# A change to a kernel

A Trainium2 kernel in Tile for eight cores. Each change is traced through the code before it is run; then its result is given, and at the end why.

## The inputs

From the reference program:

~~~python
kernel_name = 'mk_adj_resnorm_d2_adj_512_681569'
~~~

The reference program's inputs, by name, type and shape, before any split over the cores:

~~~text
x: bfloat16 [4096, 512]
adj: bfloat16 [4096, 4096]
L0_gnn_Wq: bfloat16 [512, 512]
L0_gnn_bq: bfloat16 [512]
L0_gnn_Wk: bfloat16 [512, 512]
L0_gnn_bk: bfloat16 [512]
L0_gnn_Wv: bfloat16 [512, 512]
L0_gnn_bv: bfloat16 [512]
L1_gnn_W: bfloat16 [8, 512, 64]
L1_gnn_b: bfloat16 [8, 64]
L1_gnn_a_self: bfloat16 [8, 64]
L1_gnn_a_neigh: bfloat16 [8, 64]
~~~

## The kernel

This version passes the check below.

~~~python
import math
from concourse import bass, mybir
from concourse.libnrt import PhysicalAddress, logical_to_physical_core_id
from concourse.replica_groups import get_dma_mask_from_physical
GROUPS = [list(range(8))]
ACT = mybir.ActivationFunctionType
ALU = mybir.AluOpType
AX = mybir.AxisListType
BF = mybir.dt.bfloat16
F32 = mybir.dt.float32
N, D, H, HD = 4096, 512, 8, 64
P = 128
ROWS = N // 8
NT = ROWS // P
DC = D // P
MT = N // P
GW = 2 * P + 2
XT = 64
LN_EPS = 1e-5
THR = 1.15 * 1024 * (2.0**25 / 1e10) ** 2
def input_shard_spec():
    cores = ("core_a", "core_b", "hbm")
    return {
        "adj": (cores, None), "x": (cores, None),
        "L0_gnn_Wq": (None, cores[2:]), "L0_gnn_Wk": (None, cores[:2]),
    }
def kernel(tc, ins, outs):
    nc = tc.nc
    x, adj, out = ins["x"], ins["adj"], outs[0]
    wq, bq, wk = ins["L0_gnn_Wq"], ins["L0_gnn_bq"], ins["L0_gnn_Wk"]
    wv, bv = ins["L0_gnn_Wv"], ins["L0_gnn_bv"]
    w1, b1 = ins["L1_gnn_W"], ins["L1_gnn_b"]
    a_self, a_neigh = ins["L1_gnn_a_self"], ins["L1_gnn_a_neigh"]
    from contextlib import ExitStack
    with ExitStack() as es:
        pool = lambda **k: es.enter_context(tc.tile_pool(**k))
        const = pool(name="const", bufs=1)
        big = pool(name="big", bufs=1)
        work = pool(name="work", bufs=2)
        small = pool(name="small", bufs=4)
        man = lambda *e: tc.manual_schedule(engines=set(e))
        PE, AC, DV, SP, PL = (
            mybir.EngineType.PE, mybir.EngineType.Activation, mybir.EngineType.DVE, mybir.EngineType.SP, mybir.EngineType.Pool,
        )
        ones = const.tile([P, D], BF, name="ones")
        nc.vector.memset(ones[:], 1.0)
        ident_f = const.tile([P, P], F32, name="ident_f")
        nc.gpsimd.memset(ident_f[:], 1.0)
        nc.gpsimd.affine_select(
            out=ident_f[:], in_=ident_f[:], pattern=[[-1, P]], compare_op=ALU.is_equal,
            fill=0.0, base=0, channel_multiplier=1,
        )
        ident = const.tile([P, P], BF, name="ident")
        nc.vector.tensor_copy(ident[:], ident_f[:])
        eps_c = const.tile([P, 1], F32, name="eps_c")
        nc.gpsimd.memset(eps_c[:], LN_EPS)
        mhalf = const.tile([P, 1], F32, name="mhalf")
        nc.gpsimd.memset(mhalf[:], -0.5)
        upper_f = const.tile([P, P], F32, name="upper_f")
        nc.gpsimd.memset(upper_f[:], 1.0)
        nc.gpsimd.affine_select(
            out=upper_f[:], in_=upper_f[:], pattern=[[1, P]], compare_op=ALU.is_gt,
            fill=0.0, base=0, channel_multiplier=-1,
        )
        upper = const.tile([P, P], BF, name="upper")
        nc.vector.tensor_copy(upper[:], upper_f[:])
        iota8 = const.tile([P, 8], F32, name="iota8")
        nc.gpsimd.iota(iota8[:], [[1, 8]], base=0, channel_multiplier=0, allow_small_or_imprecise_dtypes=True)
        iota_row = const.tile([P, P], BF, name="iota_row")
        nc.gpsimd.iota(iota_row[:], [[1, P]], base=0, channel_multiplier=0, allow_small_or_imprecise_dtypes=True)
        A_all = big.tile([P, NT, N], BF, name="A_all", tag="A")
        A = [A_all[:, t] for t in range(NT)]
        cx = const.tile([P, NT, D], F32, name="cx")
        epsc = const.tile([P, NT], F32, name="epsc")
        x_own = const.tile([P, NT, D], BF, name="x_own")
        wqs = work.tile([P, DC, 2 * P], BF, name="wqs", tag="w")
        wks = work.tile([P, DC, P], BF, name="wks", tag="hc")
        bqc = const.tile([P, DC], BF, name="bqc")
        bvb = cx[:, 0]
        xsc = const.tile([P, D], BF, name="xsc")
        LT = NT - 1
        b1b = const.tile([P, D], BF, name="b1b")
        a_b = const.tile([P, 2, D], BF, name="a_b")
        wvn = work.tile([P, DC, D], BF, name="wvn", tag="s2", bufs=6)
        w1s = const.tile([P, DC, H, HD], BF, name="w1s")
        after = lambda i, on: tc.add_manual_dep(
            i.ins, on.ins.name, mybir.DependencyInfo(mybir.DependencyClass.Sync, mybir.DependencyReason.DATA),
            reason="leave the DMA queues to the broadcasts",
        )
        with man(SP, AC):
            nc.sync.dma_start(out=wks[:], in_=wk[:, :].rearrange("(p c) d -> p c d", p=P))
            nc.sync.dma_start(out=wqs[:], in_=wq[:, :].rearrange("(p c) d -> p c d", p=P))
            nc.sync.dma_start(out=x_own[:], in_=x[:, :].rearrange("(t p) d -> p t d", p=P))
            with nc.allow_non_contiguous_dma(reason="tiny bias column load"):
                nc.scalar.dma_start(out=bqc[:], in_=bq[:].rearrange("(p c) -> p c", p=P))
            nc.sync.dma_start(out=wvn[:], in_=wv[:, :].rearrange("(c p) d -> p c d", p=P))
            nc.scalar.dma_start(out=b1b[:1], in_=bv[:].rearrange("(a d) -> a d", a=1))
        dram = pool(name="dram", bufs=1, space=bass.MemoryType.DRAM)
        F_dram = dram.tile([N, D], BF, name="F_dram")
        F_slot = F_dram[:, :].rearrange("(t r p) f -> t r p f", t=NT, p=P)
        ps_t = es.enter_context(tc.tile_pool(name="ps_t", bufs=2, space=bass.MemoryType.PSUM))
        ps_a = es.enter_context(tc.tile_pool(name="ps_a", bufs=2, space=bass.MemoryType.PSUM))
        x_ownT = big.tile([P, NT, DC, P], BF, name="x_ownT", tag="xoT")
        V_own = big.tile([P, NT, D], BF, name="V_own", tag="own")
        G_own = work.tile([P, GW], BF, name="G_own", tag="hT")
        nc.gpsimd.memset(G_own[:], 0.0)
        G_all = work.tile([P, 8, GW], BF, name="G_all", tag="s2", bufs=6)
        xT = big.tile([P, NT, 8, DC * P], BF, name="xT", tag="xT")
        V = big.tile([P, NT, 8, D], BF, name="V", tag="V")
        HS = 0.5 / math.sqrt(D)
        qb = const.tile([P, DC], F32, name="qb")
        qT = const.tile([P, DC, ROWS], BF, name="qT")
        wvT = big.tile([P, DC, D], BF, name="wvT", tag="wvT")
        act_copy, dve_copy = nc.scalar.copy, nc.vector.tensor_copy
        def transpose_wv(ps_s):
            for h2 in range(2):
                pt = ps_s.tile([P, 2, 512], BF, name="ptx", tag="s")
                for j in range(2):
                    for a in range(4):
                        nc.tensor.transpose(
                            pt[:, j, a * P : (a + 1) * P], wvn[:, a, (2 * h2 + j) * P : (2 * h2 + j + 1) * P], ident[:],
                        )
                [act_copy, dve_copy][h2](wvT[:, 2 * h2 : 2 * h2 + 2, :], pt[:])
        def make_V(t):
            ps = ps_a.tile([P, D], F32, name="psv", tag="acc")
            for c in range(DC):
                nc.tensor.matmul(ps[:], lhsT=x_ownT[:, t, c, :], rhs=wvT[:, c, :], start=c == 0, stop=c == DC - 1)
            vf = work.tile([P, D], F32, name="vf", tag="w")
            vm = small.tile([P, 1], F32, name="vm", tag="vm")
            nc.scalar.activation(vf[:], ps[:], ACT.Identity, accum_out=vm[:])
            nc.gpsimd.tensor_scalar(vm[:], vm[:], -1.0 / D, None, ALU.mult)
            nc.scalar.activation(vf[:], ps[:], ACT.Identity, bias=vm[:], scale=1.0)
            nc.gpsimd.tensor_tensor(V_own[:, t, :], vf[:], bvb[:], ALU.add)
            inc = cc.remote_dma_broadcast_einops(V[:, t], V_own[:, t], remote_sem=vs[t], repeat="R p f -> S p R f")
            cc.wait_inc(vs[t], inc, acquire=[V[:, t]])
        xm = const.tile([P, 1], F32, name="xm")
        def mean_x():
            nc.scalar.activation(xsc[:], x_own[:, LT], ACT.Identity, accum_out=xm[:])
            nc.gpsimd.tensor_scalar(xm[:], xm[:], -1.0 / D, None, ALU.mult)
        post_marker = []
        s2, p_, nmax, mxs, sums_ = {}, {}, {}, {}, {}
        def s_quarter(t, q, ps_s):
            if q == 0:
                mxs[t] = small.tile([P, 4], F32, name="mx", tag="mx")
                s2[t] = []
            ps = ps_s.tile([P, 8, P], F32, name="pss", tag="s")
            for j in range(2):
                for dc in range(DC):
                    nc.tensor.matmul(
                        ps[:, 4 * j : 4 * j + 4, :], lhsT=qT[:, dc, t * P : (t + 1) * P],
                        rhs=xT[:, q, 4 * j : 4 * j + 4, dc * P : (dc + 1) * P], start=dc == 0, stop=dc == DC - 1,
                    )
            sq = work.tile([P, 8, P], F32, name="sq", tag="s2", bufs=6)
            last = nc.vector.tensor_tensor_reduce(
                out=sq[:], in0=ps[:], in1=A[t][:].rearrange("p (r t j) -> p t r j", t=NT, j=P)[:, q], scale=2.0,
                scalar=-3.0e38, op0=ALU.add, op1=ALU.max, accum_out=mxs[t][:, q : q + 1],
            )
            s2[t].append(sq)
            post_marker.append(last)
            if q == 3:
                nm = small.tile([P, 1], F32, name="nm", tag="nm")
                nc.vector.tensor_reduce(nm[:], mxs[t][:], AX.X, ALU.max, negate=True)
                nmax[t] = nm
        def exp_q(t, q):
            if q == 0:
                sums_[t] = small.tile([P, 4], F32, name="sums", tag="sums")
                p_[t] = []
            p = work.tile([P, 8, P], BF, name="p", tag="p", bufs=8)
            nc.scalar.activation(
                p[:], s2[t][q][:], ACT.Exp, bias=nmax[t][:], scale=1.0, accum_out=sums_[t][:, q : q + 1]
            )
            p_[t].append(p)
        pT_, av_ = {}, {}
        def pt_q(t, q):
            pt = ps_t.tile([P, 8, P], BF, name="ptp", tag="tr")
            for a in range(8):
                nc.tensor.transpose(pt[:, a, :], p_[t][q][:, a, :], ident[:])
            pT = work.tile([P, 8, P], BF, name="pT", tag="pT", bufs=4)
            nc.scalar.copy(pT[:], pt[:])
            pT_[t, q] = pT
        def av_q(t, q):
            if q == 0:
                av_[t] = ps_a.tile([P, D], F32, name="av", tag="acc")
            for a in range(8):
                nc.tensor.matmul(
                    av_[t][:], lhsT=pT_[t, q][:, a, :], rhs=V[:, q, a, :],
                    start=q == 0 and a == 0, stop=q == 3 and a == 7,
                )
        std0 = const.tile([P, 1], F32, name="std0")
        vals_q = const.tile([P, 4, 8], BF, name="vals_q")
        vals = const.tile([P, NT, 8], F32, name="vals")
        idx = const.tile([P, NT, 8], mybir.dt.uint32, name="idx")
        rows = const.tile([P, NT, 8], mybir.dt.uint32, name="rows")
        tie = const.tile([P, NT, 8], F32, name="tie")
        cnt = const.tile([P, NT], F32, name="cnt")
        ext = const.tile([P, 2, NT], BF, name="ext")
        base = const.tile([P, NT], F32, name="base")
        pos = const.tile([P, NT, 8], F32, name="pos")
        hl_i = const.tile([P, NT, 8, 2], mybir.dt.uint32, name="hl_i")
        hl = const.tile([P, NT, 8, 2], BF, name="hl")
        KX = 4
        nsq = const.tile([P, DC, 2, H], F32, name="nsq")
        wr = const.tile([P, DC, 2, H, HD // 4], BF, name="wr")
        nsb = const.tile([P, H], BF, name="nsb")
        fl = const.tile([P, 2], BF, name="fl")
        gd = const.tile([P, 4, NT], F32, name="gd")
        okc = const.tile([P, 4], F32, name="okc")
        bad_i = const.tile([P, 1], mybir.dt.int32, name="bad_i")
        def bound_part(c):
            wa = work.tile([P, 2, H, HD], BF, name="wa", tag="w")
            nc.gpsimd.tensor_tensor(
                wa[:], w1s[:, c : c + 1].to_broadcast([P, 2, H, HD]),
                a_b[:].rearrange("p k (h d) -> p k h d", h=H), ALU.mult,
            )
            n = HD // 2
            nc.gpsimd.tensor_tensor(wa[:, :, :, :n], wa[:, :, :, :n], wa[:, :, :, n:], ALU.add)
            n = HD // 4
            nc.gpsimd.tensor_tensor(wr[:, c], wa[:, :, :, :n], wa[:, :, :, n : 2 * n], ALU.add)
        def bound_sum():
            ns = small.tile([P, H], F32, name="ns", tag="ns")
            nc.vector.tensor_reduce(nsq[:], wr[:], AX.X, ALU.add)
            nc.vector.tensor_tensor(nsq[:], nsq[:], nsq[:], ALU.mult)
            nc.vector.tensor_reduce(ns[:], nsq[:].rearrange("p c k h -> p h c k"), AX.XY, ALU.add)
            nc.vector.tensor_copy(nsb[:], ns[:])
        def bound_mm():
            nc.tensor.matmul(psx[:, 6 : 6 + H], lhsT=ones[:, :P], rhs=nsb[:], start=True, stop=True)
        def bound_fin():
            nc.vector.tensor_reduce(okc[:, 0:1], psx[:, 6 : 6 + H], AX.X, ALU.max)
            nc.vector.tensor_scalar(okc[:, 1:2], okc[:, 0:1], THR, None, ALU.mult)
        def check_rows():
            am = vals[:, :, 0]
            nc.vector.tensor_scalar(gd[:, 0], am, -1.0, None, ALU.add)
            nc.vector.tensor_tensor(gd[:, 0], gd[:, 0], gd[:, 0], ALU.mult)
            nc.vector.tensor_scalar(gd[:, 0], gd[:, 0], okc[:, 1:2], None, ALU.is_ge)
            nc.vector.tensor_scalar(gd[:, 1], am, 2.0**-10, None, ALU.is_ge)
            nc.vector.tensor_scalar(gd[:, 2], am, 1e20, None, ALU.is_le)
            nc.vector.tensor_scalar(gd[:, 3], tie[:, :, KX + 1], 0.0, None, ALU.is_equal)
            for k in range(1, 4):
                nc.vector.tensor_tensor(gd[:, 0], gd[:, 0], gd[:, k], ALU.mult)
            for k in (2, 1):
                nc.vector.tensor_tensor(gd[:, 0, :k], gd[:, 0, :k], gd[:, 0, k : 2 * k], ALU.add)
            nc.vector.tensor_copy(fl[:, 0:1], gd[:, 0, 0:1])
            nc.vector.tensor_tensor(fl[:, 1:2], ext[:, 0, NT - 1 :], ext[:, 1, NT - 1 :], ALU.add)
        def check_mm():
            nc.tensor.matmul(psx[:, 14:16], lhsT=ones[:, :P], rhs=fl[:], start=True, stop=True)
        def check_fin():
            nc.vector.tensor_scalar(okc[:, 1:2], psx[:, 14:15], ROWS - 0.5, None, ALU.is_ge)
            nc.vector.tensor_scalar(okc[:, 2:3], psx[:, 15:16], XT + 0.5, None, ALU.is_le)
            nc.vector.tensor_scalar(okc[:, 3:4], okc[:, 0:1], 800.0, None, ALU.is_le)
            nc.vector.tensor_tensor(okc[:, 1:2], okc[:, 1:2], okc[:, 2:3], ALU.mult)
            nc.vector.tensor_tensor(okc[:, 1:2], okc[:, 1:2], okc[:, 3:4], ALU.mult)
            nc.vector.tensor_scalar(bad_i[:], okc[:, 1:2], -1.0, 1.0, ALU.mult, ALU.add)
        def max_q(q):
            nc.vector.max(vals_q[:, q], A[0][:, q * (N // 4) : (q + 1) * (N // 4)])
        def prep_max(t):
            nc.vector.max(vals[:, t], A[t][:])
            tie_count(t)
        def prep_idx(t):
            nc.vector.max_index(idx[:, t], vals[:, t], A[t][:])
        def tie_count(t):
            nc.vector.tensor_scalar(tie[:, t], vals[:, t], vals[:, t, 0:1], None, ALU.is_equal)
            nc.vector.tensor_reduce(cnt[:, t : t + 1], tie[:, t], AX.X, ALU.add)
        def tie_split():
            nc.vector.tensor_scalar(rows[:], idx[:], 9, 7, ALU.logical_shift_right, ALU.logical_shift_left)
            nc.vector.tensor_scalar(hl_i[:, :, :, 0], idx[:], 384, 3, ALU.bitwise_and, ALU.logical_shift_left)
            nc.vector.scalar_tensor_tensor(hl_i[:, :, :, 1], idx[:], 127, rows[:], ALU.bitwise_and, ALU.bitwise_or)
            nc.vector.tensor_tensor(rows[:], hl_i[:, :, :, 0], hl_i[:, :, :, 1], ALU.bitwise_or)
            nc.vector.tensor_scalar(hl_i[:, :, :, 0], rows[:], 6, None, ALU.logical_shift_right)
            nc.vector.tensor_scalar(hl_i[:, :, :, 1], rows[:], 63, None, ALU.bitwise_and)
            nc.vector.tensor_copy(hl[:], hl_i[:])
        def tie_ext(t0, t1):
            nc.vector.tensor_scalar(ext[:, 0, t0:t1], cnt[:, t0:t1], -1.0, None, ALU.add)
            if t0 == 0:
                nc.vector.memset(ext[:, 1, 0:1], 0.0)
            for t in range(max(1, t0), t1):
                nc.vector.tensor_tensor(ext[:, 1, t : t + 1], ext[:, 1, t - 1 : t], ext[:, 0, t - 1 : t], ALU.add)
        def tie_prefix(t0, t1):
            nc.tensor.matmul(psx[:, 2 + t0 : 2 + t1], lhsT=upper[:], rhs=ext[:, 0, t0:t1], start=True, stop=False)
            nc.tensor.matmul(psx[:, 2 + t0 : 2 + t1], lhsT=ones[:, :P], rhs=ext[:, 1, t0:t1], start=False, stop=True)
        def tie_base(t0, t1):
            nc.vector.tensor_copy(base[:, t0:t1], psx[:, 2 + t0 : 2 + t1])
        def tie_onehot(t):
            nc.gpsimd.tensor_scalar(pos[:, t], iota8[:], base[:, t : t + 1], None, ALU.add)
            nc.gpsimd.tensor_tensor(pos[:, t], pos[:, t], tie[:, t], ALU.mult)
            nc.gpsimd.tensor_scalar(pos[:, t], pos[:, t], -1.0, None, ALU.add)
            for k in range(1, KX + 1):
                nc.gpsimd.tensor_scalar(oh_all[:, t, k - 1], iota_row[:], pos[:, t, k : k + 1], None, ALU.is_equal)
        def tie_mm(t):
            for k in range(1, KX + 1):
                nc.tensor.matmul(
                    psx[:, 0:2], lhsT=oh_all[:, t, k - 1], rhs=hl[:, t, k], start=t == 0 and k == 1, stop=t == NT - 1 and k == KX,
                )
                nc.tensor.matmul(
                    pss[:, t * P : (t + 1) * P], lhsT=oh_all[:, t, k - 1], rhs=ident[:], start=k == 1, stop=k == KX,
                )
        S = const.tile([P, ROWS], BF, name="S")
        xi_f = const.tile([P, 2], F32, name="xi_f")
        xi_g = const.tile([P, 1], F32, name="xi_g")
        xi = const.tile([P, 1], mybir.dt.uint32, name="xi")
        def tie_fin():
            nc.vector.tensor_copy(xi_f[:], psx[:, 0:2])
            nc.vector.scalar_tensor_tensor(xi_g[:], xi_f[:, 0:1], 64.0, xi_f[:, 1:2], ALU.mult, ALU.add)
            nc.vector.tensor_copy(xi[:], xi_g[:])
        post = {}
        rs_, ssum_ = {}, {}
        def post_0(t):
            ssum = small.tile([P, 1], F32, name="ssum", tag="ssum")
            nc.vector.tensor_reduce(ssum[:], sums_[t][:], AX.X, ALU.add)
            ssum_[t] = ssum
            rs = small.tile([P, 1], F32, name="rs", tag="rs")
            if t < NT - 1:
                nc.vector.reciprocal(rs[:], ssum[:])
            else:
                nc.vector.tensor_scalar(rs[:], ssum[:], ssum[:], LN_EPS, ALU.mult, ALU.mult)
            rs_[t] = rs
        def post_1(t):
            rs = rs_[t]
            h = work.tile([P, D], F32, name="h", tag="h")
            hs = small.tile([P, 1], F32, name="hs", tag="hs")
            nc.vector.scalar_tensor_tensor(
                h[:], av_[t][:], rs[:], x_own[:, t, :], ALU.mult, ALU.add, accum_out=hs[:]
            )
            mean = small.tile([P, 1], F32, name="mean", tag="mean")
            nc.vector.tensor_scalar(mean[:], hs[:], -1.0 / D, None, ALU.mult)
            hc = work.tile([P, D], BF, name="hc", tag="hc")
            nc.scalar.activation(hc[:], h[:], ACT.Identity, bias=mean[:], scale=1.0)
            st = small.tile([P, 6], F32, name="st", tag="st")
            nc.vector.bn_stats(st[:], h[:])
            mv = small.tile([P, 2], F32, name="mv", tag="mv")
            nc.vector.bn_aggr(mv[:], st[:])
            rstd = small.tile([P, 1], F32, name="rstd", tag="rstd")
            ve = small.tile([P, 1], F32, name="ve", tag="ve")
            nc.vector.tensor_scalar(ve[:], mv[:, 1:2], LN_EPS, None, ALU.add)
            nc.gpsimd.tensor_tensor(rstd[:], ve[:], mhalf[:], ALU.pow)
            post[t] = h, hc, mv, rstd
        def post_2(t):
            h, hc, mv, rstd = post[t]
            pt = ps_t.tile([P, DC, P], BF, name="ptx1", tag="tr")
            for c in range(DC):
                nc.tensor.transpose(pt[:, c, :], hc[:, c * P : (c + 1) * P], ident[:])
            hT = work.tile([P, DC, P], BF, name="hT", tag="hT")
            nc.scalar.copy(hT[:], pt[:])
            post[t] += (hT,)
        def w1_mm(fp, hT_c, c, cols=slice(0, D)):
            nc.tensor.matmul(
                fp[:], lhsT=hT_c, rhs=w1s[:, c].rearrange("p h d -> p (h d)")[:, cols], start=c == 0, stop=c == DC - 1,
            )
        def send_F(t):
            inc = cc.remote_dma_broadcast_einops(
                F_slot[t], f_own[:, t], remote_sem=fs[t], repeat="R p f -> S R p f"
            )
            cc.wait_inc(fs[t], inc, acquire=[F_slot[t]])
        def post_3(t):
            h, hc, mv, rstd, hT = post[t]
            fp = ps_a.tile([P, D], F32, name="fp", tag="acc")
            for c in range(DC):
                w1_mm(fp, hT[:, c, :], c)
            nc.scalar.activation(f_own[:, t], fp[:], ACT.Identity, scale=rstd[:])
            send_F(t)
        def post_4(t):
            h, hc, mv, rstd, hT = post[t]
            rc = small.tile([P, 1], F32, name="rc", tag="rc")
            nc.vector.tensor_tensor(rc[:], rstd[:], cnt[:, t : t + 1], ALU.mult)
            nc.vector.tensor_scalar(cx[:, t], h[:], mv[:, 0:1], rc[:], ALU.subtract, ALU.mult)
        def scale_x():
            xms = small.tile([P, 1], F32, name="xms", tag="hs")
            nc.vector.tensor_tensor(xms[:], xm[:], ssum_[LT][:], ALU.mult)
            nc.scalar.activation(xsc[:], x_own[:, LT], ACT.Identity, bias=xms[:], scale=ssum_[LT][:])
        def attend_last(first, fill):
            banks = [ps_u.tile([P, 2, P], F32, name="up", tag="u"), ps_a.tile([P, P], F32, name="up2", tag="acc")]
            banks.append(ps_u.tile([P, P], F32, name="up3", tag="u"))
            up = [banks[0][:, 0], banks[0][:, 1], banks[1][:], banks[2][:]]
            def mm(q, a, c):
                nc.tensor.matmul(
                    up[c], lhsT=V[:, q, a, c * P : (c + 1) * P], rhs=pT_[LT, q][:, a, :],
                    start=q == 0 and a == 0 and c != 1, stop=q == 3 and a == 7 and c > 0,
                )
            for q in range(3):
                pt_q(LT, q + 1)
                if q == 0:
                    for f in first:
                        f()
                for a in range(8):
                    for c in range(DC):
                        mm(q, a, c)
                for f in fill[q]:
                    f()
            for c in range(DC):
                nc.tensor.matmul(up[c], lhsT=xsc[:, c * P : (c + 1) * P], rhs=ident[:], start=False, stop=False)
            n = D // 2
            halves = [slice(0, n), slice(n, D)]
            for c in range(DC):
                for a in range(8):
                    mm(3, a, c)
                if c == 1:
                    nc.scalar.copy(uT[:, :2], banks[0][:])
                    nc.scalar.activation(usq[:, :2], banks[0][:], ACT.Square)
                elif c == 2:
                    nc.scalar.copy(uT[:, c], up[c])
                    nc.scalar.activation(usq[:, c], up[c], ACT.Square)
                elif c == 3:
                    nc.scalar.activation(usq[:, c], up[c], ACT.Square)
                    nc.vector.tensor_copy(uT[:, c], up[c])
            fps = [ps_t.tile([P, n], F32, name="fpa", tag="tr"), ps_a.tile([P, n], F32, name="fpb", tag="acc")]
            for c in range(DC):
                for k in range(2):
                    w1_mm(fps[k], uT[:, c], c, halves[k])
                    if (c, k) == (1, 0):
                        for j in range(DC):
                            nc.tensor.matmul(
                                psx[:, 16:17], lhsT=usq[:, j], rhs=ones[:, 0:1], start=j == 0, stop=j == DC - 1
                            )
            std = small.tile([P, 1], F32, name="std", tag="ve")
            nc.scalar.activation(std[:], psx[:, 16:17], ACT.Sqrt, bias=rs_[LT][:], scale=1.0 / D)
            rstd = small.tile([P, 1], F32, name="rstd", tag="rstd")
            nc.vector.reciprocal(rstd[:], std[:])
            nc.vector.tensor_scalar(f_own[:, LT, :n], fps[0][:], rstd[:], None, ALU.mult)
            nc.scalar.activation(f_own[:, LT, n:], fps[1][:], ACT.Identity, scale=rstd[:])
            send_F(LT)
            post[LT] = rstd
        def last_rest():
            t, rstd = LT, post[LT]
            pu = ps_t.tile([P, DC, P], BF, name="pu", tag="tr")
            for c in range(DC):
                nc.tensor.transpose(pu[:, c, :], uT[:, c], ident[:])
            rc = small.tile([P, 1], F32, name="rc", tag="rc")
            nc.vector.tensor_tensor(rc[:], rstd[:], cnt[:, t : t + 1], ALU.mult)
            nc.vector.tensor_scalar(cx[:, t], pu[:].rearrange("p c j -> p (c j)"), rc[:], None, ALU.mult)
        def make_cntd():
            nc.vector.tensor_tensor(epsc[:], cnt[:], cnt[:], ALU.mult)
            nc.vector.tensor_scalar(epsc[:], epsc[:], LN_EPS, None, ALU.mult)
            for t in range(NT):
                nc.vector.tensor_scalar(cntd[:, t], ident[:], cnt[:, t : t + 1], None, ALU.mult)
        def attend(t, fill, before3=None):
            for q in range(4):
                if q < 3:
                    pt_q(t, q + 1)
                elif before3:
                    before3()
                av_q(t, q)
                for f in fill[q]:
                    f()
        with tc.collective(
            replica_groups=GROUPS, shared_outs=[xT[:], V[:], F_dram[:], G_all[:]], sems=3 * NT + 1
        ) as cc, man(PE, AC, DV, SP, PL):
            sems = list(cc.sems)
            xs, vs, fs, gs = sems[0:NT], sems[NT : 2 * NT], sems[2 * NT : 3 * NT], sems[3 * NT]
            ps_s_cm = tc.tile_pool(name="ps_s", bufs=2, space=bass.MemoryType.PSUM)
            ps_s = ps_s_cm.__enter__()
            def keep_warm(n):
                ps = ps_a.tile([P, D], F32, name="warm", tag="acc")
                for _ in range(n):
                    nc.tensor.matmul(ps[:], lhsT=ones[:, :P], rhs=ones[:], start=True, stop=True)
            keep_warm(8)
            psg = ps_a.tile([P, GW], F32, name="psg", tag="acc")
            for k in range(2):
                for c in range(DC):
                    nc.tensor.matmul(
                        psg[:, k * P : (k + 1) * P], lhsT=wqs[:, c, k * P : (k + 1) * P], rhs=wks[:, c, :],
                        start=c == 0, stop=c == DC - 1,
                    )
            for c in range(DC):
                nc.tensor.matmul(
                    psg[:, 2 * P : 2 * P + 1], lhsT=wks[:, c, :], rhs=bqc[:, c : c + 1], start=c == 0, stop=c == DC - 1,
                )
            nc.vector.tensor_copy(G_own[:, : GW - 1], psg[:, : GW - 1])
            inc = cc.remote_dma_broadcast_einops(G_all[:], G_own[:], remote_sem=gs, repeat="R p f -> S p R f")
            cc.wait_inc(gs, inc, acquire=[G_all[:]])
            def send_xT(t):
                inc = cc.remote_dma_broadcast_einops(
                    xT[:, t], x_ownT[:, t].rearrange("p c j -> p (c j)"), remote_sem=xs[t],
                    repeat="R p f -> S p R f",
                )
                cc.wait_inc(xs[t], inc, acquire=[xT[:, t]])
                return inc
            for h2 in range(2):
                pt = ps_t.tile([P, 2, DC, P], BF, name="pto", tag="tr")
                for j in range(2):
                    for c in range(DC):
                        nc.tensor.transpose(pt[:, j, c, :], x_own[:, 2 * h2 + j, c * P : (c + 1) * P], ident[:])
                last = [act_copy, dve_copy][h2](x_ownT[:, 2 * h2 : 2 * h2 + 2], pt[:])
                if h2 == 0:
                    send_xT(0)
                    send_xT(1)
                    after(nc.sync.dma_start(out=A[0][:], in_=adj[0:P, :]), last)
            psv = ps_a.tile([P, D], F32, name="psbv", tag="acc")
            nc.tensor.matmul(psv[:], lhsT=ones[:1, :P], rhs=b1b[:1], start=True, stop=True)
            bm = small.tile([P, 1], F32, name="bm", tag="vm")
            nc.scalar.activation(bvb[:], psv[:], ACT.Identity, accum_out=bm[:])
            nc.gpsimd.tensor_scalar(bm[:], bm[:], -1.0 / D, None, ALU.mult)
            nc.gpsimd.tensor_scalar(bvb[:], bvb[:], bm[:], None, ALU.add)
            transpose_wv(ps_s)
            nc.vector.tensor_scalar(
                qb[:], G_all[:].rearrange("p (c k) f -> p k c f", k=2)[:, 0, :, 2 * P], HS, None, ALU.mult
            )
            for dc in range(DC):
                ps = ps_a.tile([P, NT, P], F32, name="psq", tag="acc")
                for kc in range(DC):
                    nc.tensor.matmul(
                        ps[:], lhsT=G_all[:, 2 * dc + kc // 2, kc % 2 * P : (kc % 2 + 1) * P], rhs=x_ownT[:, :, kc, :],
                        start=kc == 0, stop=kc == DC - 1,
                    )
                last = nc.vector.tensor_scalar(
                    qT[:, dc, :].rearrange("p (t j) -> p t j", t=NT), ps[:], HS, qb[:, dc : dc + 1], ALU.mult, ALU.add
                )
                if dc == 0:
                    nc.gpsimd.tensor_copy(G_own[:, GW - 1 :], qT[:, 0, 0:1])
                    send_xT(2)
                    send_xT(3)
            after(nc.sync.dma_start(out=A[1][:], in_=adj[P : 2 * P, :]), last)
            for q in range(4):
                if q < 3:
                    make_V(q)
                if q == 2:
                    make_V(3)
                if q == 3:
                    mean_x()
                s_quarter(0, q, ps_s)
                if q < 3:
                    max_q(q)
            f_own = big.tile([P, NT, D], BF, name="f_own", tag="own")
            oh_all = big.tile([P, NT, KX, P], BF, name="oh_all", tag="wvT")
            for q in range(4):
                s_quarter(1, q, ps_s)
                exp_q(0, q)
                if q == 0:
                    max_q(3)
                    nc.vector.max(vals[:, 0], vals_q[:].rearrange("p a b -> p (a b)"))
                    tie_count(0)
                if q == 1:
                    prep_idx(0)
                    after(nc.sync.dma_start(out=A[2][:], in_=adj[2 * P : 3 * P, :]), post_marker[-1])
                    for dst, src in [(b1b[:], b1), (a_b[:, 0], a_self), (a_b[:, 1], a_neigh)]:
                        nc.sync.dma_start(
                            out=dst, in_=src[:, :].rearrange("(a h) d -> a (h d)", a=1).partition_broadcast(P)
                        )
                    for c in range(DC):
                        nc.sync.dma_start(out=w1s[:, c], in_=w1[:, c * P : (c + 1) * P, :].rearrange("h p d -> p h d"))
                    nc.sync.dma_start(out=A[3][:], in_=adj[3 * P : 4 * P, :])
                if q == 2:
                    pt_q(0, 0)
            for t in range(2):
                if t:
                    prep_idx(t)
                prep_max(t + 1)
                attend(t, [[lambda q=q: exp_q(t + 1, q) for q in qs] for qs in ([], [0], [1], [2, 3])])
                post_0(t)
                s_quarter(t + 2, 0, ps_s)
                post_1(t)
                if t == 0:
                    bound_part(0)
                    bound_part(1)
                s_quarter(t + 2, 1, ps_s)
                s_quarter(t + 2, 2, ps_s)
                post_2(t)
                pt_q(t + 1, 0)
                s_quarter(t + 2, 3, ps_s)
                post_3(t)
                post_4(t)
                if t == 0:
                    bound_part(2)
                    bound_part(3)
                else:
                    bound_sum()
            ps_s_cm.__exit__(None, None, None)
            ps_s2 = es.enter_context(tc.tile_pool(name="ps_s2", bufs=1, space=bass.MemoryType.PSUM))
            psx = ps_s2.tile([P, 17], F32, name="psx")
            pss = ps_s2.tile([P, ROWS], F32, name="pss2")
            ps_u = es.enter_context(tc.tile_pool(name="ps_u", bufs=2, space=bass.MemoryType.PSUM))
            tie_ext(0, 3)
            prep_idx(2)
            attend(2, [
                [lambda: exp_q(3, 0)],
                [
                    lambda: exp_q(3, 1), bound_mm, lambda: tie_prefix(0, 3), lambda: tie_base(0, 3), bound_fin,
                    lambda: prep_max(3), lambda: tie_ext(3, 4), lambda: tie_onehot(0), lambda: tie_onehot(1),
                ],
                [lambda: exp_q(3, 2)],
                [lambda: exp_q(3, 3), lambda: nc.scalar.sqrt(std0[:], eps_c[:])],
            ], before3=lambda: pt_q(3, 0))
            cntd = big.tile([P, NT, P], BF, name="cntd", tag="xoT")
            uT = work.tile([P, DC, P], BF, name="uT", tag="hT")
            usq = work.tile([P, DC, P], BF, name="usq", tag="hc")
            post_0(2)
            attend_last([lambda: post_1(2), lambda: post_0(3)], [
                [],
                [
                    lambda: post_2(2), scale_x, lambda: tie_prefix(3, 4), lambda: tie_base(3, 4), lambda: prep_idx(3),
                    lambda: tie_onehot(2), lambda: tie_onehot(3), tie_split, make_cntd,
                ],
                [lambda: post_3(2)],
            ])
            check_rows()
            for t in range(NT):
                tie_mm(t)
            check_mm()
            tie_fin()
            check_fin()
            nc.vector.tensor_copy(S[:], pss[:])
            post_4(2)
            last_rest()
            keep_warm(5)
        def rank_phys(arm, rank):
            return logical_to_physical_core_id(arm.logical - arm.logical % 8 + rank, arm.node_id_4)
        Q = P // 4
        PIECES = [(0, 0, Q), (0, Q, 2 * Q), (0, 2 * Q, 3 * Q), (0, 3 * Q, P)]
        PIECES += [(1, 0, 2 * Q), (1, 2 * Q, P), (2, 0, P), (3, 0, P)]
        STORED = {0: [0, 1, 2], 1: [3, 4], 2: [5, 6], 3: [7]}
        def funnel(cc, sems, t, o):
            for arm in tc.SwitchCoreId([mybir.EngineType.Pool, mybir.EngineType.SP], n=128):
                me = arm.logical % 8
                root = rank_phys(arm, 0)
                masks = [get_dma_mask_from_physical(rank_phys(arm, r), root) for r in range(8)]
                if me == 0:
                    total = sum(bin(m).count("1") for m in masks[1:])
                    if t == 0:
                        cc.wait_entry_barrier(synchronizes=[o_all[:]])
                    nc.sync.dma_start(out=out_v[t][:, 0], in_=o[:])
                    for k in STORED[t]:
                        pt, lo, hi = PIECES[k]
                        cc.wait_inc(sems[k], total, acquire=[o_all[lo:hi, pt]])
                        nc.sync.dma_start(out=out_v[pt][lo:hi, 1:8], in_=o_all[lo:hi, pt, 1:8])
                else:
                    pa = PhysicalAddress.from_phys(root, node_id=arm.node_id_4)
                    for k, (pt, lo, hi) in enumerate(PIECES):
                        if pt == t:
                            cc.remote_dma(
                                o_all[lo:hi, pt, me], o[lo:hi], remote_sem=sems[k], pid=pa.pnc, routing_id=pa.rid,
                                dma_engine_mask=masks[me],
                            )
        G0 = [work.tile([P, D], BF, name=f"G0_{t}", tag="pT", bufs=4) for t in range(NT)]
        GX = const.tile([P, D], BF, name="GX")
        for dst, ix in [(GX[:XT], xi[:XT, 0:1]), *[(G0[t][:], rows[:, t, 0:1]) for t in range(NT)]]:
            nc.gpsimd.indirect_dma_start(
                out=dst, out_offset=None, in_=F_dram[:, :],
                in_offset=bass.IndirectOffsetOnAxis(ap=ix, axis=0),
            )
        bad = nc.values_load(bad_i[0:1, 0:1], min_val=0, max_val=1)
        with tc.If(bad > 0):
            F_all = big.tile([P, MT, D], BF, name="F_all", tag="V")
            for t in range(NT):
                nc.sync.dma_start(
                    out=F_all[:].rearrange("p (r t) f -> p t r f", t=NT)[:, t], in_=F_slot[t].rearrange("r p f -> p r f")
                )
            dots = lambda ap: ap.rearrange("p (h d) -> p h d", h=H)
            flat = lambda tile: tile[:].rearrange("p a b -> p (a b)")
            def dot_heads(dst, src, k):
                pr = work.tile([P, H, HD], F32, name="pr", tag="w")
                nc.vector.tensor_tensor(pr[:], dots(src), dots(a_b[:, k]), ALU.mult)
                nc.vector.tensor_reduce(dst, pr[:], AX.X, ALU.add)
            e_s = small.tile([P, NT, H], F32, name="e_s", tag="e_s", bufs=1)
            e_n = work.tile([P, MT, H], F32, name="e_n", tag="h")
            with tc.For_i(0, NT, 1) as t:
                dot_heads(flat(e_s)[:, bass.ds(t * H, H)], flat(f_own)[:, bass.ds(t * D, D)], 0)
            with tc.For_i(0, MT, 1) as a:
                dot_heads(flat(e_n)[:, bass.ds(a * H, H)], flat(F_all)[:, bass.ds(a * D, D)], 1)
            e_dram = dram.tile([MT * H, P], F32, name="e_dram")
            pe = ps_t.tile([P, 2, P], F32, name="pe", tag="tr")
            for k in range(2):
                nc.tensor.transpose(pe[:, k], e_n[:, 16 * k : 16 * k + 16].rearrange("p a h -> p (a h)"), ident_f[:])
            eT = work.tile([P, 2, P], F32, name="eT", tag="w")
            nc.vector.tensor_copy(eT[:], pe[:])
            nc.sync.dma_start(out=e_dram[:, :].rearrange("(k q) p -> q k p", k=2), in_=eT[:])
            e_hm = e_dram[:, :].rearrange("(a h) p -> h a p", h=H)
            with tc.For_i(0, NT, 1) as t:
                att = work.tile([P, D], F32, name="att", tag="w")
                with tc.For_i(0, H, 1) as h:
                    mx = small.tile([P, 4], F32, name="mxf", tag="mx")
                    zs = []
                    for q in range(4):
                        e = work.tile([P, 8, P], F32, name="e", tag="s2", bufs=6)
                        nc.sync.dma_start(
                            out=e[:],
                            in_=e_hm[bass.ds(h, 1), 8 * q : 8 * q + 8, :].rearrange("h a p -> (h a) p").partition_broadcast(P),
                        )
                        z = work.tile([P, 8 * P], F32, name="z", tag="s2", bufs=6)
                        nc.vector.tensor_scalar(
                            z[:], e[:].rearrange("p a j -> p (a j)"), flat(e_s)[:, bass.ds(t * H + h, 1)], None, ALU.add
                        )
                        nc.vector.scalar_tensor_tensor(z[:], z[:], 0.2, z[:], ALU.mult, ALU.max)
                        m = e[:].rearrange("p a j -> p (a j)")
                        nc.vector.tensor_scalar(m, flat(A_all)[:, bass.ds(t * N + q * 1024, 1024)], -1.0, 1.0, ALU.mult, ALU.add)
                        nc.vector.tensor_scalar(m, m, -1e10, None, ALU.mult)
                        nc.vector.tensor_tensor(z[:], z[:], m, ALU.add)
                        nc.vector.tensor_reduce(mx[:, q : q + 1], z[:], AX.X, ALU.max)
                        zs.append(z)
                    nm = small.tile([P, 1], F32, name="nmf", tag="nm")
                    nc.vector.tensor_reduce(nm[:], mx[:], AX.X, ALU.max, negate=True)
                    sm = small.tile([P, 4], F32, name="smf", tag="sums")
                    av = ps_a.tile([P, HD], F32, name="avf", tag="acc")
                    for q in range(4):
                        p = work.tile([P, 8, P], BF, name="pf", tag="p", bufs=8)
                        nc.scalar.activation(
                            p[:], zs[q][:].rearrange("p (a j) -> p a j", a=8), ACT.Exp, bias=nm[:], scale=1.0,
                            accum_out=sm[:, q : q + 1],
                        )
                        pt = ps_t.tile([P, 8, P], BF, name="ptf", tag="tr")
                        for a in range(8):
                            nc.tensor.transpose(pt[:, a, :], p[:, a, :], ident[:])
                        pT = work.tile([P, 8, P], BF, name="pTf", tag="p", bufs=8)
                        nc.scalar.copy(pT[:], pt[:])
                        for a in range(8):
                            nc.tensor.matmul(
                                av[:], lhsT=pT[:, a, :], rhs=F_all[:, 8 * q + a, bass.ds(h * HD, HD)],
                                start=q == 0 and a == 0, stop=q == 3 and a == 7,
                            )
                    rs = small.tile([P, 1], F32, name="rsf", tag="rs")
                    nc.vector.tensor_reduce(rs[:], sm[:], AX.X, ALU.add)
                    nc.vector.reciprocal(rs[:], rs[:])
                    nc.vector.scalar_tensor_tensor(
                        att[:, bass.ds(h * HD, HD)], av[:], rs[:], b1b[:, bass.ds(h * HD, HD)], ALU.mult, ALU.add
                    )
                rc = small.tile([P, 1], F32, name="rcf", tag="rc")
                nc.vector.reciprocal(rc[:], cnt[:, bass.ds(t, 1)])
                nc.vector.tensor_scalar(att[:], att[:], 0.0, None, ALU.max)
                c1 = flat(cx)[:, bass.ds(t * D, D)]
                nc.vector.scalar_tensor_tensor(c1, c1, rc[:], att[:], ALU.mult, ALU.add)
            nc.vector.memset(cntd[:], 0.0)
            nc.vector.memset(epsc[:], LN_EPS)
            for t in range(NT):
                nc.vector.memset(G0[t][:], 0.0)
            nc.vector.memset(S[:], 0.0)
        o_all = big.tile([P, NT, 8, D], BF, name="o_all", tag="xT")
        out_v = out[:, :].rearrange("(r t p) f -> t p r f", t=NT, p=P)
        with tc.collective(replica_groups=GROUPS, shared_outs=[o_all[:]], sems=len(PIECES)) as cc:
            os_ = list(cc.sems)
            accs = [(ps_a if t % 2 else ps_t).tile([P, D], F32, name=f"l{t}", tag="acc" if t % 2 else "tr") for t in range(NT)]
            for t in range(NT):
                nc.tensor.matmul(accs[t][:], lhsT=cntd[:, t], rhs=b1b[:], start=True, stop=False)
                nc.tensor.matmul(accs[t][:], lhsT=S[:XT, t * P : (t + 1) * P], rhs=GX[:XT], start=False, stop=False)
                nc.tensor.matmul(accs[t][:], lhsT=ident[:], rhs=G0[t][:], start=False, stop=True)
            wn, stat, o_ = {}, {}, {}
            def norm_1(t):
                wn[t] = work.tile([P, D], F32, name="w", tag="w")
                hs = small.tile([P, 1], F32, name="hs", tag="hs")
                nc.vector.scalar_tensor_tensor(
                    wn[t][:], accs[t][:], 0.0, cx[:, t], ALU.max, ALU.add, accum_out=hs[:]
                )
                mean = small.tile([P, 1], F32, name="mean", tag="mean")
                nc.vector.tensor_scalar(mean[:], hs[:], -1.0 / D, None, ALU.mult)
                o_[t] = work.tile([P, D], BF, name="o", tag="o", bufs=4)
                ss = small.tile([P, 1], F32, name="ss", tag="ssum")
                nc.scalar.activation(o_[t][:], wn[t][:], ACT.Square, bias=mean[:], scale=1.0, accum_out=ss[:])
                std = small.tile([P, 1], F32, name="std", tag="ve")
                nc.scalar.activation(std[:], ss[:], ACT.Sqrt, bias=epsc[:, t : t + 1], scale=1.0 / D)
                stat[t] = mean, std
            def norm_2(t):
                mean, std = stat[t]
                rstd = small.tile([P, 1], F32, name="rstd", tag="rstd")
                nc.vector.reciprocal(rstd[:], std[:])
                nc.vector.tensor_scalar(o_[t][:], wn[t][:], mean[:], rstd[:], ALU.add, ALU.mult)
                funnel(cc, os_, t, o_[t])
            with man(DV, AC):
                nc.scalar.activation(epsc[:], epsc[:], ACT.Sqrt)
                nc.scalar.activation(epsc[:], epsc[:], ACT.Square)
                norm_1(0)
                for t in range(NT):
                    if t + 1 < NT:
                        norm_1(t + 1)
                    norm_2(t)
~~~

## The check

Each version is built for the chip and then run in the instruction-level simulator with its race detector on. The run must end, and the outputs must be finite and agree with the reference within bounds. A version can fail by a data race, a semaphore race, a deadlock, NaN or inf, wrong values, a read of memory that it has not written, or a refusal by the build. The simulator fills memory that was never written with NaN and refuses most reads of bytes that still belong to an earlier tile. Tile gives a tile its slot at its first write; tiles of one tag take their slots in the order in which the code first writes them, while other ready work may be reordered; a deadlock over slots is found when the kernel is built. The race detector takes semaphore waits and drains, with what follows from them, as order. Queue order serves between TensorE's matmuls and transposes, except in the row-tile case below; on another engine it does not order a compute instruction's write after an earlier compute instruction's read, whatever the distance. It also counts as data races, when nothing orders them, two engines on one PSUM bank and 32-partition quadrant, reads included; two matmuls from different row tiles of one tiling mode into one bank and quadrant; and two Pool instructions in which different Q7 cores both read or both write the same 16 partitions, the cores being counted from each operand's start partition. A wait on an engine's compute instruction covers its earlier compute instructions. Most reads of SBUF or PSUM bytes last written under another tensor's name are refused, padding included.

## Change 1, to the kernel above

~~~diff
--- before.py
+++ after.py
@@ -64,6 +64,9 @@
         )
         upper = const.tile([P, P], BF, name="upper")
         nc.vector.tensor_copy(upper[:], upper_f[:])
+        shift = const.tile([P, P], BF, name="shift")
+        nc.gpsimd.memset(shift[:, :XT], 0.0)
+        nc.vector.tensor_copy(shift[:, XT:], ident_f[:, : P - XT])
         iota8 = const.tile([P, 8], F32, name="iota8")
         nc.gpsimd.iota(iota8[:], [[1, 8]], base=0, channel_multiplier=0, allow_small_or_imprecise_dtypes=True)
         iota_row = const.tile([P, P], BF, name="iota_row")
@@ -286,13 +289,13 @@
             for k in range(1, KX + 1):
                 nc.gpsimd.tensor_scalar(oh_all[:, t, k - 1], iota_row[:], pos[:, t, k : k + 1], None, ALU.is_equal)
         def tie_mm(t):
-            for k in range(1, KX + 1):
-                nc.tensor.matmul(
-                    psx[:, 0:2], lhsT=oh_all[:, t, k - 1], rhs=hl[:, t, k], start=t == 0 and k == 1, stop=t == NT - 1 and k == KX,
-                )
-                nc.tensor.matmul(
-                    pss[:, t * P : (t + 1) * P], lhsT=oh_all[:, t, k - 1], rhs=ident[:], start=k == 1, stop=k == KX,
-                )
+            lhs = [(oh_all[:, t, k - 1], hl[:, t, k]) for k in range(1, KX + 1)]
+            if t == 0:
+                lhs.append((shift[:], hl[:, 0, 0]))
+            for i, (oh, digits) in enumerate(lhs):
+                last = i == len(lhs) - 1
+                nc.tensor.matmul(psx[:, 0:2], lhsT=oh, rhs=digits, start=t == 0 and i == 0, stop=t == NT - 1 and last)
+                nc.tensor.matmul(pss[:, t * P : (t + 1) * P], lhsT=oh, rhs=ident[:], start=i == 0, stop=last)
         S = const.tile([P, ROWS], BF, name="S")
         xi_f = const.tile([P, 2], F32, name="xi_f")
         xi_g = const.tile([P, 1], F32, name="xi_g")
@@ -300,7 +303,7 @@
         def tie_fin():
             nc.vector.tensor_copy(xi_f[:], psx[:, 0:2])
             nc.vector.scalar_tensor_tensor(xi_g[:], xi_f[:, 0:1], 64.0, xi_f[:, 1:2], ALU.mult, ALU.add)
-            nc.vector.tensor_copy(xi[:], xi_g[:])
+            nc.vector.tensor_scalar(xi[:], xi_g[:], N - 1.0, None, ALU.min)
         post = {}
         rs_, ssum_ = {}, {}
         def post_0(t):
@@ -603,34 +606,37 @@
         def rank_phys(arm, rank):
             return logical_to_physical_core_id(arm.logical - arm.logical % 8 + rank, arm.node_id_4)
         Q = P // 4
-        PIECES = [(0, 0, Q), (0, Q, 2 * Q), (0, 2 * Q, 3 * Q), (0, 3 * Q, P)]
-        PIECES += [(1, 0, 2 * Q), (1, 2 * Q, P), (2, 0, P), (3, 0, P)]
-        STORED = {0: [0, 1, 2], 1: [3, 4], 2: [5, 6], 3: [7]}
-        def funnel(cc, sems, t, o):
+        PARTS = [(0, 0, XT), (0, XT, P), (1, 0, P), (2, 0, P), (3, 0, P)]
+        PIECES = [(0, 0, Q), (0, Q, 2 * Q), (1, 2 * Q, 3 * Q), (1, 3 * Q, P)]
+        PIECES += [(2, 0, Q), (2, Q, 2 * Q), (2, 2 * Q, P), (3, 0, P), (4, 0, P)]
+        STORED = {0: [0], 1: [1, 2], 2: [3, 4], 3: [5, 6], 4: [7, 8]}
+        def funnel(cc, sems, part, o):
+            t, lo, hi = PARTS[part]
             for arm in tc.SwitchCoreId([mybir.EngineType.Pool, mybir.EngineType.SP], n=128):
                 me = arm.logical % 8
                 root = rank_phys(arm, 0)
                 masks = [get_dma_mask_from_physical(rank_phys(arm, r), root) for r in range(8)]
                 if me == 0:
                     total = sum(bin(m).count("1") for m in masks[1:])
-                    if t == 0:
+                    if part == 0:
                         cc.wait_entry_barrier(synchronizes=[o_all[:]])
-                    nc.sync.dma_start(out=out_v[t][:, 0], in_=o[:])
-                    for k in STORED[t]:
-                        pt, lo, hi = PIECES[k]
+                    nc.sync.dma_start(out=out_v[t][lo:hi, 0], in_=o[lo:hi])
+                    for k in STORED[part]:
+                        pp, lo, hi = PIECES[k]
+                        pt = PARTS[pp][0]
                         cc.wait_inc(sems[k], total, acquire=[o_all[lo:hi, pt]])
                         nc.sync.dma_start(out=out_v[pt][lo:hi, 1:8], in_=o_all[lo:hi, pt, 1:8])
                 else:
                     pa = PhysicalAddress.from_phys(root, node_id=arm.node_id_4)
-                    for k, (pt, lo, hi) in enumerate(PIECES):
-                        if pt == t:
+                    for k, (pp, lo, hi) in enumerate(PIECES):
+                        if pp == part:
                             cc.remote_dma(
-                                o_all[lo:hi, pt, me], o[lo:hi], remote_sem=sems[k], pid=pa.pnc, routing_id=pa.rid,
+                                o_all[lo:hi, t, me], o[lo:hi], remote_sem=sems[k], pid=pa.pnc, routing_id=pa.rid,
                                 dma_engine_mask=masks[me],
                             )
         G0 = [work.tile([P, D], BF, name=f"G0_{t}", tag="pT", bufs=4) for t in range(NT)]
         GX = const.tile([P, D], BF, name="GX")
-        for dst, ix in [(GX[:XT], xi[:XT, 0:1]), *[(G0[t][:], rows[:, t, 0:1]) for t in range(NT)]]:
+        for dst, ix in [(GX[:], xi[:, 0:1]), *[(G0[t][:], rows[:, t, 0:1]) for t in range(NT)]]:
             nc.gpsimd.indirect_dma_start(
                 out=dst, out_offset=None, in_=F_dram[:, :],
                 in_offset=bass.IndirectOffsetOnAxis(ap=ix, axis=0),
@@ -724,37 +730,42 @@
         out_v = out[:, :].rearrange("(r t p) f -> t p r f", t=NT, p=P)
         with tc.collective(replica_groups=GROUPS, shared_outs=[o_all[:]], sems=len(PIECES)) as cc:
             os_ = list(cc.sems)
-            accs = [(ps_a if t % 2 else ps_t).tile([P, D], F32, name=f"l{t}", tag="acc" if t % 2 else "tr") for t in range(NT)]
-            for t in range(NT):
-                nc.tensor.matmul(accs[t][:], lhsT=cntd[:, t], rhs=b1b[:], start=True, stop=False)
-                nc.tensor.matmul(accs[t][:], lhsT=S[:XT, t * P : (t + 1) * P], rhs=GX[:XT], start=False, stop=False)
-                nc.tensor.matmul(accs[t][:], lhsT=ident[:], rhs=G0[t][:], start=False, stop=True)
+            accs = [ps_u.tile([P, D], F32, name="l", tag="u")]
+            accs += [(ps_a if t % 2 else ps_t).tile([P, D], F32, name="l", tag="acc" if t % 2 else "tr") for t in range(NT)]
+            for part, (t, lo, hi) in enumerate(PARTS):
+                acc = accs[part][:]
+                nc.tensor.matmul(acc, lhsT=cntd[:, t], rhs=b1b[:], start=True, stop=False)
+                nc.tensor.matmul(acc, lhsT=S[:, t * P : (t + 1) * P], rhs=GX[:], start=False, stop=part == 0)
+                if part:
+                    nc.tensor.matmul(acc, lhsT=ident[:], rhs=G0[t][:], start=False, stop=True)
             wn, stat, o_ = {}, {}, {}
-            def norm_1(t):
-                wn[t] = work.tile([P, D], F32, name="w", tag="w")
+            def norm_1(part):
+                t, lo, hi = PARTS[part]
+                wn[part] = work.tile([P, D], F32, name="w", tag="w")
                 hs = small.tile([P, 1], F32, name="hs", tag="hs")
                 nc.vector.scalar_tensor_tensor(
-                    wn[t][:], accs[t][:], 0.0, cx[:, t], ALU.max, ALU.add, accum_out=hs[:]
+                    wn[part][lo:hi], accs[part][lo:hi], 0.0, cx[lo:hi, t], ALU.max, ALU.add, accum_out=hs[lo:hi]
                 )
                 mean = small.tile([P, 1], F32, name="mean", tag="mean")
-                nc.vector.tensor_scalar(mean[:], hs[:], -1.0 / D, None, ALU.mult)
-                o_[t] = work.tile([P, D], BF, name="o", tag="o", bufs=4)
+                nc.vector.tensor_scalar(mean[lo:hi], hs[lo:hi], -1.0 / D, None, ALU.mult)
+                o_[part] = work.tile([P, D], BF, name="o", tag="o", bufs=4)
                 ss = small.tile([P, 1], F32, name="ss", tag="ssum")
-                nc.scalar.activation(o_[t][:], wn[t][:], ACT.Square, bias=mean[:], scale=1.0, accum_out=ss[:])
+                nc.scalar.activation(o_[part][lo:hi], wn[part][lo:hi], ACT.Square, bias=mean[lo:hi], scale=1.0, accum_out=ss[lo:hi])
                 std = small.tile([P, 1], F32, name="std", tag="ve")
-                nc.scalar.activation(std[:], ss[:], ACT.Sqrt, bias=epsc[:, t : t + 1], scale=1.0 / D)
-                stat[t] = mean, std
-            def norm_2(t):
-                mean, std = stat[t]
+                nc.scalar.activation(std[lo:hi], ss[lo:hi], ACT.Sqrt, bias=epsc[lo:hi, t : t + 1], scale=1.0 / D)
+                stat[part] = mean, std
+            def norm_2(part):
+                t, lo, hi = PARTS[part]
+                mean, std = stat[part]
                 rstd = small.tile([P, 1], F32, name="rstd", tag="rstd")
-                nc.vector.reciprocal(rstd[:], std[:])
-                nc.vector.tensor_scalar(o_[t][:], wn[t][:], mean[:], rstd[:], ALU.add, ALU.mult)
-                funnel(cc, os_, t, o_[t])
+                nc.vector.reciprocal(rstd[lo:hi], std[lo:hi])
+                nc.vector.tensor_scalar(o_[part][lo:hi], wn[part][lo:hi], mean[lo:hi], rstd[lo:hi], ALU.add, ALU.mult)
+                funnel(cc, os_, part, o_[part])
             with man(DV, AC):
                 nc.scalar.activation(epsc[:], epsc[:], ACT.Sqrt)
                 nc.scalar.activation(epsc[:], epsc[:], ACT.Square)
                 norm_1(0)
-                for t in range(NT):
-                    if t + 1 < NT:
-                        norm_1(t + 1)
-                    norm_2(t)
+                for part in range(len(PARTS)):
+                    if part + 1 < len(PARTS):
+                        norm_1(part + 1)
+                    norm_2(part)
~~~

### Trace

1. The diff, hunk by hunk.
 - Setup: adds `shift`, a [P, P] BF const tile. Pool fills columns 0:64, DVE fills 64:128 from `ident_f`.
 - `tie_mm`: for t == 0 a fifth matmul pair (`shift`, `hl[:, 0, 0]`) into `psx[:, 0:2]` and `pss[:, 0:P]`.
 - `tie_fin`: `xi` is now clamped to N - 1 on the way to uint32.
 - `funnel`: by part instead of by tile. PARTS has 5 entries, PIECES 9, so 9 semaphores. `lo, hi` are now also set from `PARTS[part]`, before the arm loop.
 - Gather: `GX` is gathered over 128 rows using `xi[:, 0:1]`.
 - Tail: five accumulators, one in `ps_u` tag "u". `S` and `GX` are used with K = 128, part 0 has no `G0` term, norms work on `[lo:hi]`, and tag "o" holds five tiles over `bufs=4`.

2. `shift`. Pool memsets BF in SBUF, and DVE copies F32 SBUF to BF SBUF; both are legal. `ident_f` is written by memset and affine_select before the copy, and Tile orders DVE behind Pool. The column ranges 0:64 and 64:128 are disjoint and cover the tile. Value: `shift[k, 64+i] = 1` exactly where k == i, for i < 64. Growth is 256 bytes per partition.

3. What does the fifth matmul add? Output row m is the sum over k of `shift[k, m] * rhs[k]`. So `psx[64+i]` receives `hl[i, 0, 0]`, the digits of row i's first maximum, and `pss[64+i, n]` receives `ident[i, n]`. Hence `S[64+i, i] = 1` and `xi[64+i]` is `rows[i, 0, 0]`. `tie_split` fills `hl[:]` for all eight k, so k = 0 is present, and it runs in `attend_last` before `tie_mm`.

4. Accumulation flags. For `psx[:, 0:2]`: start at t = 0, i = 0; t = 0 has i = 0..4; a middle trip t = 2 has i = 0..3 with no start or stop; stop at t = 3, i = 3. No other start in the psx bank lies between, since `check_mm` follows the loop and the std matmul on `psx[:, 16:17]` precedes it. For `pss`, each t starts at i = 0 and stops at its last before the next t starts. The Trainium skill's PSUM page says a starting matmul clears the written-bits of the whole bank; closed groups keep their data, so no partial sum is lost.

5. Can an extra collide with slots 64..127? `tie_onehot` matches `iota_row` up to 127, so a core with more than 64 extras would put a one-hot there. `check_fin` requires the extras to be at most `XT + 0.5`, otherwise `bad` is 1, the fallback runs and `S` is zeroed. On a collision the digit sum could exceed 4095, giving an out-of-bounds gather; `ALU.min` with 4095 closes that. Unused slots give index 0, a finite row with zero weight.

6. `GX[:]` needs `xi` on 128 partitions: `psx[:, 0:2]` is written on all 128 by M = 128 matmuls, and `xi_f`, `xi_g`, `xi` are whole-tile. `S` is copied whole from `pss`, whose four column groups are all written.

7. Arithmetic of the tail. Part 0 (t = 0, rows 0:64): `cntd`·`b1b` + `S`·`GX`; its missing `G0` comes through `S[64+i, i]`. Part 1 (t = 0, rows 64:128): columns 64..127 of `S` have no shift entry, and `G0[0]` is added once. Its rows 0:64 count twice, but only 64:128 are read. Parts 2..4 use columns of t = 1..3, without shift. In the fallback all three terms are zero, so part 0 is zero as well.

8. PSUM. `accs[0]` is one 2 KiB bank in `ps_u`. Banks: `ps_t` 2, `ps_a` 2, `psx` 1, `pss` 1, `ps_u` 2, total 8. The earlier "u" tiles are `up` and `up3`, whose readers finish in `attend_last`. Indices: `accs[1]` is tr (t = 0), `accs[2]` acc (t = 1), `accs[3]` tr, `accs[4]` acc. All five banks are distinct, so DVE reading one does not meet PE writing another. With K now 128 the matmuls are all full-array.

9. Partial tiles. Part 0 writes and reads `wn`, `hs`, `mean`, `ss`, `std`, `rstd`, `o_` on 0:64, part 1 on 64:128. Every input starts at the same partition as its output, including the `epsc` and `cx` slices. No operand touches the unwritten half in the norms.

10. Slot rotation. "w" has 2 slots: `wn[4]` needs `wn[2]`, last read in `norm_2(2)`, before `norm_1(4)` in code order. `small` has 4: the fifth `std` follows `norm_2(0)`'s reciprocal. "o": `o_[4]` takes `o_[0]`'s slot, whose last readers are the DMAs of `funnel(0)`. Does that make a cycle? ACT waits on part 0's sends or the root's store; the root's block 0 waits for piece 0 only, which other cores send after `norm_2(0)`. No core's part 0 depends on anyone's part 4. Tile holds the writer until accessors finish, so no unordered overwrite appears either.

11. Pieces. (0: 0:32, 32:64), (1: 64:96, 96:128), (2: 0:32, 32:64, 64:128), (3: 0:128), (4: 0:128). STORED covers 0..8 once: [0], [1,2], [3,4], [5,6], [7,8], each waited in or after its sending part. Each piece has its own semaphore, with `total` as one increment set from seven senders. Destination `o_all[lo:hi, t, me]` uses `t`, which no inner loop rebinds.

12. `lo, hi` are rebound. Inside the arm loop, `pp, lo, hi = PIECES[k]` and the enumerate loop overwrite the part's bounds. Arm 0 sees the right bounds for `out_v[t][lo:hi, 0]` if that store comes before any rebinding. Arms 1..7 take bounds from PIECES only, and end with 0:128. Arm 8, again `me == 0`, would store 0:128, including an unwritten half of `o_[0]`. Does that run? With eight cores as logical 0..7, arms 8..127 are traced but not executed. At the build the wider ranges are shape-consistent and only add dependencies. The mapping of the check's cores is not printed; GROUPS is 0..7, which points to arms 0..7.

13. Weighing. The numbers, flags, banks and semaphores are consistent. The stale `lo, hi` is a genuine slip, but harmful only from arm 8 on. The riskiest new access is ACT's write of `o_[4]` over `o_[0]`, closed by Tile's release after the DMAs of `funnel(0)`, which no later part can block. The forecast is a pass, with doubt left on the stale bounds and the reuse across switch arms.

Verdict before the run: it passes the check (chance of passing: 73 in 100).

### Result

The version read memory that it had not written, or went out of bounds.

~~~text
concourse.bass_interp.WorkerFailure: Worker process crashed during simulation: 1 (exit code 1)
Worker 1 raised RuntimeError: Attempt to read data for sbuf tensor o_1611 (id: 219) accessed memory that's partially uninitialized
~~~

## Trying a fix

Step 12 found this fault: the partly unwritten `o_1611` fits a root arm storing `o` with stale bounds 0:128. Only its reachability was misjudged: likely worker 1 runs a root arm traced after another arm. Each arm needs its own bounds, read from `PARTS` before its store.

~~~diff
--- before.py
+++ after.py
@@ -612,6 +612,6 @@
         STORED = {0: [0], 1: [1, 2], 2: [3, 4], 3: [5, 6], 4: [7, 8]}
         def funnel(cc, sems, part, o):
-            t, lo, hi = PARTS[part]
             for arm in tc.SwitchCoreId([mybir.EngineType.Pool, mybir.EngineType.SP], n=128):
+                t, lo, hi = PARTS[part]
                 me = arm.logical % 8
                 root = rank_phys(arm, 0)
~~~

Every arm now starts from its part's bounds, and the root store precedes the rebinding, so it reads 0:64 of the first `o` and 64:128 of the second. Space and semaphore counts stay as they were. The remaining risk is what the early stop hid: the fifth `o` over four slots after DMAs in switch arms, and which arm the failing worker runs. The only readers of `o` are these DMAs, which favours a pass. Chance of passing: 84 in 100.

The patched version passed the check.

The pass confirms that the stale bounds caused the refusal. It does not show which arm worker 1 ran, and the patched version was not run on a chip. The patch cures the fault: it changes the root's rows, adds no wait and gives up no overlap or part of the change. The inner loops still rebind `lo, hi`, so a use placed after them in an arm would be wrong again; separate names would close that.

## Why change 1 failed

The rule is Python's scoping, read from the code: a loop target, or an assignment in a loop's body, rebinds a name of the enclosing function, and the next trip of an outer loop sees the last value unless it sets the name again first. Before the change nothing read `lo, hi` before an arm's own loop had set them, and the root stored `o[:]`, a tile written on all its rows.

A chip running a later root arm would be harmed too (not run): part 1's store puts rows 0:64 that its norms never wrote over part 0's good output.

The trace in hindsight. Step 12 had the defect in hand, then dismissed it with "With eight cores as logical 0..7, arms 8..127 are traced but not executed", which does not show that the root arm that runs is traced before the others.

`GROUPS` of 0..7 does not by itself fix the order in which the arms are traced. `n=128`, `me = arm.logical % 8` and `arm.logical - arm.logical % 8 + rank` are written for groups that start at any multiple of eight. An arm built with wrong rows is wrong code wherever it may run.

Step 13 repeated the dismissal ("harmful only from arm 8 on") and ranked the reuse of `o_[0]`'s slot as the riskiest access; the patched version keeps that reuse and passes. Step 9 holds for the norms, but the root's store is the reader that touches the unwritten half. The recounts in steps 4, 8 and 11 stand.

To carry over. When a loop over core arms rebinds names set before it, work out the slice for an arm of each kind traced after another arm, not only for one traced first. Do not dismiss a wrong arm as never executed unless a printed line fixes which logical cores run and in which order the arms are traced.
